# A change to a kernel

A Trainium2 kernel in raw Bass. Each change is traced through the code before it is run; then its result is given, and at the end why.

## The inputs

The reference program's inputs, by name, type and shape:

~~~text
x: float32 [2, 512, 128]
cond_1024: float32 [2, 128]
L0_cond_weight: float32 [128, 128]
L0_attn_w_qkv: float32 [384, 128]
L0_attn_w_out: float32 [128, 128]
L0_cond2_W_router: float32 [8, 256]
L0_cond2_router_bias: float32 [8]
L0_cond2_s_w1: float32 [2, 256, 128]
L0_cond2_s_w3: float32 [2, 256, 128]
L0_cond2_s_w2: float32 [2, 128, 256]
L0_cond2_r_w1: float32 [8, 128, 128]
L0_cond2_r_w2: float32 [8, 128, 128]
L0_ffn_W1: float32 [128, 32]
L0_ffn_b1: float32 [32]
L0_ffn_W2: float32 [32, 8]
L0_ffn_b2: float32 [8]
L0_ffn_Wa: float32 [8, 128, 512]
L0_ffn_Wb: float32 [8, 512, 128]
~~~

## The kernel

This version passes the check below. Parts that the changes do not touch are left out, as marked.

~~~python
import numpy as np
from contextlib import ExitStack
import concourse.bass as bass
from concourse import mybir
ALU = mybir.AluOpType
ACT = mybir.ActivationFunctionType
AX = mybir.AxisListType
F32 = mybir.dt.float32
F32R = mybir.dt.float32r
BF16 = mybir.dt.bfloat16
U32 = mybir.dt.uint32
P = 128
B, S, D = 2, 512, 128
NT = B * S
H, HD = 16, 8
HG = 4
NG = H // HG
GROUPS = B * NG
KB = S // P
VC = 2 * HD
MXU = 12
# ... lines 22 to 24 left out
EXPERTS, SHARED, HID_S, HID_R = 8, 2, 256, 128
ZONES, TOPZ, DFF, RH = 8, 3, 512, 32
MX_UNITS = [(0, (0, 1)), (0, (2, 3)), (1, (0, 1)), (1, (2, 3))] + \
           [(qb, (j,)) for qb in (2, 3) for j in range(HG)]
SH_UNITS = SHARED * HID_S // P
EXP_UNITS = SH_UNITS + EXPERTS
ZM = DFF // P
FFN_UNITS = TOPZ * ZM
E_TOTAL = B * EXP_UNITS
STEPS = B * TOPZ
UNITS = [u for b in range(B) for u in
         [("shared", b, i) for i in range(SH_UNITS)] + [("routed", b, e) for e in range(EXPERTS)]] + \
# ... lines 37 to 42 stand in the diff
C_SEL, C_ID, C_MASK, C_ONE, C_SELE = 0, 512, 640, 768, 1024
C_END = C_SELE + EXPERTS * P
W_OUT, W_R, W_RB, W_IOTA, W_Z1, W_Z2, W_B1, W_B2, W_ID = 0, 128, 144, 152, 160, 192, 200, 201, 209
W_END = W_ID + P
def f32_of(ap):
    return ap.bitcast(F32)
def spread(units, others):
    total = sum(c for c, _ in others)
    order, done, k = [], 0.0, 0
    for cost, what in others:
        while k < len(units) and done >= k * total / len(units):
            order.append(units[k])
            k += 1
        order.append(what)
        done += cost
    return order + units[k:]
def program(nc, io, scratch, out):
    ctx = ExitStack()
    with ctx:
        def sb(name, shape, dt=F32):
            return ctx.enter_context(nc.sbuf_tensor("t_" + name, shape, dt))
        def sem(name):
# ... lines 65 to 71 stand in the diff
        dvar = sb("dvar", [P, B])
        dexp = sb("dexp", [P, B])
        dinv = sb("dinv", [P, B])
        w_cond_sq = sb("w_cond_sq", [P, D])
        xT = sb("xT", [P, NT])
        small = sb("small", [P, W_END])
# ... lines 78 to 81 left out
        qk_hi = sb("qk_hi", [P, 2, S], F32R)
        q_mov = sb("q_mov", [P, 2, S], F32R)
        stacked = sb("stacked", [P, 2 * GROUPS, S], F32R)
        v_all = sb("v_all", [P, (GROUPS * KB * HG + 1) * VC])
# ... lines 86 to 95 left out
        up_hi = sb("up_hi", [P, UP_COLS], F32R)
        up_lo = sb("up_lo", [P, UP_COLS], F32R)
# ... lines 98 to 110 left out
        zone_b, x2 = flat[1][:, 0:8, :], flat[1][:, 8:10, :]
        x1_hi, x1_lo = stacked[:, 0:2, :], stacked[:, 2:4, :]
        x2_hi, x2_lo = stacked[:, 4:6, :], stacked[:, 6:8, :]
        zone_w = [stacked[:, 8:12, :], stacked[:, 12:16, :], k_pad[0][:], k_pad[1][:]]
        h_hi = [q_pad[0][:, r, :] for r in range(RING)]
        h_lo = [q_pad[1][:, r, :] for r in range(RING)]
        gates_t = [q_pad[b][:, RING, :] for b in range(B)]
        sel_e = sel[:].rearrange("p g t m -> p (g t) m")[:, 0:EXPERTS, :]
        act_out = [raw[:, r * S:(r + 1) * S] for r in range(RING)]
        hidden = [raw[:, (RING + r) * S:(RING + r + 1) * S] for r in range(RING)]
# ... lines 121 to 123 left out
        logit_neg, e_neg, e_one, sig, rank = (sb(x, shape_g) for x in ("logit_neg", "e_neg", "e_one", "sig", "rank"))
        top = sb("top", [P, B, KB, 8])
        top_i = sb("top_i", [P, B, KB, 8], U32)
        top_f = sb("top_f", [P, B, KB, 2])
        eq0, eq1, chosen, s_sel = (sb(x, shape_g) for x in ("eq0", "eq1", "chosen", "s_sel"))
        denom, okay, denom_e, inv_d, scale_s, scale_c = (
            sb(x, [P, B, KB]) for x in ("denom", "okay", "denom_e", "inv_d", "scale_s", "scale_c"))
        part_s, part_c, gate = (sb(x, shape_g) for x in ("part_s", "part_c", "gate"))
        gate_hl = sb("gate_hl", [P, B, KB, 2 * EXPERTS])
        euler = sb("euler", [P, KB, EXPERTS])
        pooled = sb("pooled", [P, B])
        hid = sb("hid", [RH, B])
# ... lines 136 to 157 left out
        (ld_cond, ld_x1, ld_proj, ld_rot, ld_const, ld_raw, ld_small, ld_zones,
# ... lines 159 to 163 left out
         sele_ready, gates_zero, logits, negated, expneg, gate_step, gate_ready, gateT_full, gateT_copied,
         up_full, act_done, silu_done, h_ready, hi_done, lo_done, down_done, x2_ready, x2_hi_ready, x2_lo_ready,
         x12_ready, z_hid, z_tanh, z_logit, z_step, z_diff, z_exp, z_w, z_bc, z_all, zone_hi, zone_lo, y_ready,
# ... lines 167 to 171 left out
        def cols(b):
            return slice(b * S, (b + 1) * S)
        def up_cols(kind, i):
            if kind == "shared":
                e, m = divmod(i, HID_S // P)
                return [(2 * e + t) * HID_S + m * P for t in range(2)]
# ... lines 178 to 183 stand in the diff
        @block.sync
        def _(sp):
            sp.dma_start(cond[:], io["condT"]).then_inc(ld_cond, 16)
            sp.dma_start(w_cond, io["L0_cond_weight"]).then_inc(ld_cond, 16)
# ... lines 188 to 190 left out
            sp.dma_start(p0[:, 0:2 * S], io["rotary"]).then_inc(ld_rot, 16)
# ... lines 192 to 194 left out
            sp.dma_start(small[:], io["small"]).then_inc(ld_small, 16)
            def pad_q(n):
                s = n % 2
                sp.wait_ge(rep_copied, 2 * n + 1)
                if n >= 2:
                    sp.wait_ge(mx_full, (n - 1) * MXU)
# ... lines 201 to 211 left out
            def store_sums(n):
                sp.wait_ge(pv_copied, n + 1)
# ... lines 214 to 248 left out
        def _(pool):
            G = nc.gpsimd
            for s in range(2):
                last = G.memset(max_pad[s][:], 0.0)
# ... lines 253 to 268 left out
            def split(k):
                hi, lo, c, at = chunks[k]
                if k == 0:
                    pool.wait_ge(ld_raw, 16)
                G.tensor_copy(hi[:, c:c + S], raw[:, at:at + S]).then_inc(w_hi, 1)
                pool.wait_ge(w_hi, k + 1)
                G.tensor_tensor(lo[:, c:c + S], raw[:, at:at + S], f32_of(hi[:, c:c + S]),
                                ALU.subtract).then_inc(w_lo, 1)
            split(0)
            for i in range(2):
                pool.wait_ge(rope_ready, 4 + 2 * i + 2)
                pool.wait_ge(lo_ready, 2)
                G.tensor_tensor(roped[:, i, :], rope_c[:, i, :], rope_s[:, i, :], ALU.add).then_inc(roped_ready, 1)
            for i in range(2):
                pool.wait_ge(hi_ready, 2 + i + 1)
                pool.wait_ge(rep_ready, 2 * NG)
                G.tensor_tensor(qk_lo[:, i, :], roped[:, i, :], f32_of(qk_hi[:, i, :]),
                                ALU.subtract).then_inc(lo_ready, 1)
            next_split = 1
            pool.wait_ge(rep_ready, 2 * GROUPS)
            G.memset(f32_of(sel_e), 0.0).then_inc(sele_zero, 1)
            for n in range(GROUPS):
                for c in range(3):
                    pool.wait_ge(exp_done, STU * n + 2 * c + 2)
                    for o in ((0,) if c < 2 else (0, 3 * P)):
                        tri = probs[n % 2][:, c, :, o:o + P]
                        last = G.affine_select(out=tri, in_=tri, compare_op=ALU.is_ge, fill=0.0, base=0,
                                               pattern=[[0, HG], [1, P]], channel_multiplier=-1)
                    last.then_inc(masked, 1)
                    if c == 2 and next_split < len(chunks):
                        split(next_split)
                        next_split += 1
                if n == GROUPS - 2:
# ... lines 302 to 310 stand in the diff
                G.tensor_tensor(x12[:, b, :], x1[:, cols(b)], x2[:, b, :], ALU.add).then_inc(x12_ready, 1)
                pool.wait_ge(z_diff, b + 1)
                G.tensor_tensor(zexp[:, b, :], euler[0:1, 0, 0:TOPZ], zdiff[:, b, :], ALU.pow).then_inc(z_exp, 1)
                pool.wait_ge(z_all, b + 1)
                if b == 0:
                    pool.wait_ge(ld_zones, 16 * 4)
                for k in range(TOPZ):
                    z = b * TOPZ + k
                    w = zone_w[z % ZSLOTS]
                    zone = G.value_load(zidx[0:1, b, k:k + 1], min_val=0, max_val=ZONES - 1)
                    if z >= ZSLOTS:
                        pool.wait_ge(down_done, E_TOTAL + ZM * (z - ZSLOTS + 1))
                    else:
                        pool.wait_ge(pv_full, GROUPS)
                    G.tensor_copy(w[:, 0, :], zone_a[:, bass.ds(zone, 1), :]).then_inc(zone_hi, 1)
                    G.tensor_tensor(w[:, 2, :], zone_b[:, bass.ds(zone, 1), :],
                                    zw_all[:, b, k:k + 1].broadcast_to([P, DFF]), ALU.mult).then_inc(zone_hi, 1)
        @block.vector
        def _(dve):
            V = nc.vector
            V.memset(f32_of(q_pad[0][:]), 0.0).then_inc(pad0_zero, 1)
            dve.wait_ge(ld_cond, 48)
            V.tensor_scalar(ys[:], cond[:], float(np.float32(1.0) / np.sqrt(np.float32(D))), None,
                            ALU.mult).then_inc(ys_ready, 1)
            dve.wait_ge(ys_ready, 1)
            V.tensor_scalar(xs[:, 0, :], xT[:, cols(0)], ys[:, 0:1], None, ALU.mult).then_inc(xs_ready, 1)
            V.tensor_tensor(ys_sq[:], ys[:], ys[:], ALU.mult).then_inc(ys_ready, 1)
            dve.wait_ge(dsum_ready, 1)
            V.tensor_scalar(dvar[:], QM[:, 0:B], 1e-8, None, ALU.add).then_inc(dvar_ready, 1)
# ... lines 340 to 349 left out
            def reduce_max(n, u):
                s = n % 2
                qb, heads = MX_UNITS[u]
                width = P * (qb + 1)
                dve.wait_ge(mx_full, MXU * n + u + 1)
                src = MX[:, u % 2, :]
                if len(heads) == 2:
                    src = src.rearrange("p (h k) -> p h k", h=2)
                    out_ = neg_max[s][:, qb, heads[0]:heads[0] + 2]
                    V.tensor_reduce(out_, src[:, :, 0:width], AX.X, ALU.max, negate=True).then_inc(mx_reduced, 1)
                else:
                    out_ = neg_max[s][:, qb, heads[0]:heads[0] + 1]
                    V.tensor_reduce(out_, src[:, 0:width], AX.X, ALU.max, negate=True).then_inc(mx_reduced, 1)
            def place_max(n):
                s = n % 2
                dve.wait_ge(mx_reduced, MXU * (n + 1))
                if n >= 2:
                    dve.wait_ge(qm_full, n - 1)
                else:
                    dve.wait_ge(pads_early, 1)
                V.tensor_copy(max_pad[s][:, :, :, 0], neg_max[s][:]).then_inc(mhi_ready, 1)
                dve.wait_ge(mhi_ready, n + 1)
                V.tensor_tensor(max_pad[s][:, :, :, 1], neg_max[s][:], max_pad[s][:, :, :, 0],
                                ALU.subtract).then_inc(m_ready, 1)
            modulate(0)
            dve.wait_ge(ld_rot, 16)
            for i in range(2):
                rotate(0, i)
                dve.wait_ge(rope_ready, 2 * i + 2)
                V.tensor_tensor(roped[:, i, :], rope_c[:, i, :], rope_s[:, i, :], ALU.add).then_inc(roped_ready, 1)
                if i == 0:
                    dve.wait_ge(ld_x1, 16)
                    V.tensor_scalar(xs[:, 1, :], xT[:, cols(1)], ys[:, 1:2], None, ALU.mult).then_inc(xs_ready, 1)
                dve.wait_ge(hi_ready, i + 1)
                V.tensor_tensor(qk_lo[:, i, :], roped[:, i, :], f32_of(qk_hi[:, i, :]),
                                ALU.subtract).then_inc(lo_ready, 1)
            modulate(1)
            for n in range(2):
                for u in range(MXU):
                    reduce_max(n, u)
# ... lines 390 to 399 stand in the diff
                done = b * P + (part + 1) * P // parts
                V.reciprocal(packed_sum[:, c], packed_sum[:, c]).then_inc(inv_ready, P // parts)
                if part == parts - 1:
                    dve.wait_ge(inv_ready, done)
                    V.tensor_tensor(packed_out[:], packed_out[:], packed_sum[:], ALU.mult).then_inc(onorm_ready, 1)
            def residual(b):
                dve.wait_ge(proj_ready, b + 1)
                bank = psum[:, 0, :] if b == 0 else MISC
                V.tensor_tensor(x1[:, cols(b)], bank, xT[:, cols(b)], ALU.add).then_inc(x1_ready, 1)
            def x1_low(b):
                dve.wait_ge(x1_hi_ready, b + 1)
                V.tensor_tensor(x1_lo[:, b, :], x1[:, cols(b)], f32_of(x1_hi[:, b, :]),
# ... lines 412 to 460 stand in the diff
                ins.then_inc(z_step, 1)
                dve.wait_ge(z_step, zsteps[0])
            def choose_zones(b):
                dve.wait_ge(z_logit, b + 1)
                zstep(V.tensor_tensor(zl[:, b, :], MISC[0:1, 72:80], small[0:1, W_B2:W_B2 + ZONES], ALU.add))
                zstep(V.max(ztop[:, b, :], zl[:, b, :]))
                V.max_index(zidx[:, b, :], ztop[:, b, :], zl[:, b, :])
                V.tensor_scalar(zdiff[:, b, :], ztop[:, b, 0:TOPZ], ztop[:, b, 0:1], None,
                                ALU.subtract).then_inc(z_diff, 1)
            def weigh_zones(b):
                dve.wait_ge(z_exp, b + 1)
                zstep(V.tensor_reduce(zsum[:, b:b + 1], zexp[:, b, :], AX.X, ALU.add))
                zstep(V.reciprocal(zinv[:, b:b + 1], zsum[:, b:b + 1]))
                V.tensor_scalar(zw[:, b, :], zexp[:, b, :], zinv[:, b:b + 1], None, ALU.mult).then_inc(z_w, 1)
            def spread_weights(b):
                dve.wait_ge(z_bc, b + 1)
                V.tensor_copy(zw_all[:, b, :], MISC[:, 80:80 + TOPZ]).then_inc(z_all, 1)
            def zone_weights_lo(z):
# ... lines 479 to 481 left out
                zone = V.value_load(zidx[0:1, b, k:k + 1], min_val=0, max_val=ZONES - 1)
                dve.wait_ge(zone_hi, 2 * z + 2)
                if z >= ZSLOTS:
                    dve.wait_ge(down_done, E_TOTAL + ZM * (z - ZSLOTS + 1))
                dve.wait_ge(z_all, b + 1)
                V.tensor_tensor(w[:, 1, :], zone_a[:, bass.ds(zone, 1), :], f32_of(w[:, 0, :]), ALU.subtract)
                V.scalar_tensor_tensor(w[:, 3, :], zone_b[:, bass.ds(zone, 1), :], zw_all[:, b, k:k + 1],
                                       f32_of(w[:, 2, :]), ALU.mult, ALU.subtract).then_inc(zone_lo, 1)
            n_silu = [0]
            def finish_hidden(i):
                kind, b, w = UNITS[i]
                r = i % RING
                if kind == "zone":
                    return
                dve.wait_ge(act_done, i + 1)
# ... lines 497 to 503 stand in the diff
                    V.scalar_tensor_tensor(silu, act_out[r], 1.0, pair[:, 0, :], ALU.add,
                                           ALU.mult).then_inc(silu_done, 1)
                    n_silu[0] += 1
                    dve.wait_ge(silu_done, n_silu[0])
                    V.tensor_tensor(hidden[r], silu, pair[:, 1, :], ALU.mult).then_inc(h_ready, 1)
                else:
                    V.tensor_tensor(hidden[r], act_out[r], pair[:, 1, :], ALU.mult).then_inc(h_ready, 1)
            def hidden_lo(i):
                r = i % RING
                src_ = act_out[r] if UNITS[i][0] == "zone" else hidden[r]
                dve.wait_ge(hi_done, i + 1)
                if i >= RING:
                    dve.wait_ge(down_done, i - RING + 1)
                V.tensor_tensor(h_lo[r], src_, f32_of(h_hi[r]), ALU.subtract).then_inc(lo_done, 1)
            def x2_low(b):
                dve.wait_ge(x2_hi_ready, b + 1)
                V.tensor_tensor(x2_lo[:, b, :], x2[:, b, :], f32_of(x2_hi[:, b, :]),
                                ALU.subtract).then_inc(x2_lo_ready, 1)
            def add_residual(b):
# ... lines 523 to 545 stand in the diff
                extras.setdefault(at, []).append(lambda z=z: zone_weights_lo(z))
            extras.setdefault(E_TOTAL + FFN_UNITS + 1, []).append(lambda: add_residual(0))
            for i in range(N_UNITS + 1):
                if i < N_UNITS:
# ... lines 550 to 552 left out
                run(extras, i)
            add_residual(1)
        @block.scalar
        def _(act):
            A = nc.scalar
# ... lines 558 to 563 left out
            A.copy(mask_b[:], consts[:, C_MASK:C_ONE]).then_inc(const_ready, 1)
            def take_hi(b, i):
# ... lines 566 to 568 left out
                A.copy(qk_hi[:, i, :], roped[:, i, :]).then_inc(hi_ready, 1)
# ... lines 570 to 578 left out
            def copy_stacked(w):
                i = w % 2
                act.wait_ge(rep_ready, w + 1)
                if i == 0:
                    A.copy(stacked[:, w, :], ST[:, w % 4, :]).then_inc(rep_copied, 1)
                else:
                    A.activation(stacked[:, w, :], ST[:, w % 4, :], ACT.Identity,
                                 bias=consts[:, C_ONE:C_ONE + 1]).then_inc(rep_copied, 1)
            def exp(n, u):
                s = n % 2
                c, h2 = divmod(u, 2)
                act.wait_ge(st_full, STU * n + u + 1)
                if n >= 2 and u == 0:
                    act.wait_ge(pv_full, n - 1)
                w = (BANK, 3 * P, BANK)[c]
                A.activation(probs[s][:, c, 2 * h2:2 * h2 + 2, 0:w],
                             ST[:, 2 * (u % 2):2 * (u % 2) + 2, 0:w], ACT.Exp,
                             scale=float(1.0 / np.sqrt(np.float32(HD)))).then_inc(exp_done, 1)
            def copy_qm(n):
                act.wait_ge(qm_full, n + 1)
                A.copy(q_mov[:, n % 2, :], QM).then_inc(qm_copied, 1)
            def copy_pv(n):
                act.wait_ge(pv_full, n + 1)
                if n >= 2:
                    act.wait_ge(stored[n % 2], 16 * (n // 2))
                A.copy(o_sb[n % 2][:], PV).then_inc(pv_copied, 1)
# ... lines 605 to 610 stand in the diff
                copy_stacked(w)
            A.copy(ident_r[:], consts[:, C_ID:C_MASK]).then_inc(const_ready, 1)
            copy_v(0)
# ... lines 614 to 618 left out
            for w in range(2 * NG, 2 * GROUPS):
                copy_stacked(w)
            copy_qm(0)
            act.wait_ge(sele_zero, 1)
            A.copy(sel_e[0:2 * EXPERTS, :, :],
# ... lines 624 to 696 stand in the diff
            T = nc.tensor
            pe.wait_ge(pads_early, 1)
            warm = max_pad[0][:].rearrange("p a b c -> p (a b c)")
            for _ in range(WARM):
                T.matmul(ST[:, 0, :], warm[:, 0:P], warm, start=True, stop=True)
            pe.wait_ge(ys_ready, 1)
            pe.wait_ge(xs_ready, 1)
            T.matmul(PV, w_cond, xs[:, 0, :], start=True, stop=True).then_inc(cond_ready, 1)
            pe.wait_ge(ys_ready, 2)
            pe.wait_ge(sq_ready, 2)
            T.matmul(QM[:, 0:B], w_cond_sq[:], ys_sq[:], start=True, stop=True).then_inc(dsum_ready, 1)
            def modulate(b):
                pe.wait_ge(xs_ready, b + 1)
                pe.wait_ge(dvar_ready, 1)
                T.matmul(psum[:, 6 + b, :], w_cond, xs[:, b, :], start=True, stop=True).then_inc(cond_ready, 1)
# ... lines 712 to 720 left out
            def project_v(b):
                if b == 0:
                    pe.wait_ge(xc_ready, 2)
                else:
                    pe.wait_ge(v_copied, KB)
                for kb in range(KB):
                    last = T.matmul(QM[:, kb * P:(kb + 1) * P], xc[:, b, kb * P:(kb + 1) * P],
# ... lines 728 to 742 left out
            def scores_for_max(n, u):
# ... lines 744 to 751 left out
                for i, j in enumerate(heads):
# ... lines 753 to 756 left out
                    last = T.matmul(diag, mask_b[:], ident_b[:], start=False, stop=True, skip_group_check=True)
                last.then_inc(mx_full, 1)
            def lay_max_under_q(n):
# ... lines 760 to 766 left out
                for qb in range(KB):
                    last = T.matmul(QM[:, qb * P:(qb + 1) * P],
# ... lines 769 to 771 left out
            def scores_for_exp(n, u, i):
# ... lines 773 to 783 left out
                bank = ST[:, 2 * (u % 2) + i, :]
                q = q_mov[:, s, :]
                if c == 0:
                    last = T.matmul(bank, k_pad[s][:, j, 0:P], q, start=True, stop=True)
                elif c == 1:
                    last = T.matmul(bank[:, 0:3 * P], k_pad[s][:, j, P:2 * P], q[:, P:S], start=True, stop=True)
                else:
                    T.matmul(bank[:, 0:2 * P], k_pad[s][:, j, 2 * P:3 * P], q[:, 2 * P:S], start=True, stop=True)
                    last = T.matmul(bank[:, 2 * P:S], k_pad[s][:, j, 3 * P:S], q[:, 2 * P:S], start=True, stop=True)
                if i == 1:
                    last.then_inc(st_full, 1)
            def weigh_v(n, kb):
# ... lines 796 to 803 left out
                for j in range(HG):
                    v0 = ((n * KB + kb) * HG + j) * VC
                    last = T.matmul(PV[32 * j:32 * j + 32, S - w:S], v_all[:, v0:v0 + 32],
                                    probs[n % 2][:, c, j, o:o + w], start=(kb == 0), stop=(kb == KB - 1),
                                    skip_group_check=True)
                if kb == 3:
                    last.then_inc(pv_full, 1)
# ... lines 811 to 824 left out
            for k in range(2 * MXU):
                scores_for_max(k // MXU, k % MXU)
# ... lines 827 to 829 left out
                    scores_for_exp(0, u, i)
            def project_out(b):
                pe.wait_ge(onorm_ready, b + 1)
# ... lines 833 to 840 stand in the diff
                pe.wait_ge(temb_ready, B)
                pe.wait_ge(x1_ready, b + 1)
                bank = psum[:, 1, :] if b == 0 else MISC
                for t in range(KB):
                    o = bank[:, t * EXPERTS:(t + 1) * EXPERTS]
                    T.matmul(o, x1[:, b * S + t * P:b * S + (t + 1) * P], small[:, W_R:W_R + EXPERTS],
                             start=True, stop=False)
                    last = T.matmul(o, temb[:, b, :], small[:, W_R + EXPERTS:W_R + 2 * EXPERTS],
                                    start=False, stop=True)
                last.then_inc(logits, 1)
            def three(o, hi, lo, x_hi, x_lo, start, stop):
                T.matmul(o, hi, x_hi, start=start, stop=False)
                T.matmul(o, lo, x_hi, start=False, stop=False)
                return T.matmul(o, hi, x_lo, start=False, stop=stop)
            def up(i):
# ... lines 856 to 864 stand in the diff
                        pe.wait_ge(h_ready, i - RING + 1)
                    else:
                        pe.wait_ge(act_done, i - RING + 1)
                if kind == "zone":
                    z, m = b * TOPZ + w // ZM, w % ZM
                    if w == 0:
                        pe.wait_ge(x2_lo_ready, b + 1)
                    if m == 0:
                        pe.wait_ge(zone_hi, 2 * z + 2)
# ... lines 874 to 891 stand in the diff
                r = i % RING
                pe.wait_ge(lo_done, i + 1)
                first = w == 0 and kind != "routed"
# ... lines 895 to 901 stand in the diff
                        pe.wait_ge(x2_ready, B)
                    else:
                        pe.wait_ge(y_ready, b)
                if kind == "zone":
                    z, m = b * TOPZ + w // ZM, w % ZM
                    c = slice(m * P, (m + 1) * P)
                    hi, lo = zone_w[z % ZSLOTS][:, 2, c], zone_w[z % ZSLOTS][:, 3, c]
                else:
                    c = dn_col(kind, w)
                    hi, lo = dn_hi[:, c:c + D], dn_lo[:, c:c + D]
# ... lines 912 to 920 stand in the diff
                pe.wait_ge(x2_ready, b + 1)
                if b == 0:
                    pe.wait_ge(gateT_copied, B)
                else:
                    pe.wait_ge(z_all, b)
                T.matmul(MISC[0:RH, 64:65], small[:, W_Z1:W_Z1 + RH], pooled[:, b:b + 1],
                         start=True, stop=True).then_inc(z_hid, 1)
            def zone_logits(b):
                pe.wait_ge(z_tanh, b + 1)
                T.matmul(MISC[0:1, 72:80], hid[:, b:b + 1], small[0:RH, W_Z2:W_Z2 + ZONES],
                         start=True, stop=True).then_inc(z_logit, 1)
            def zone_spread(b):
                pe.wait_ge(z_w, b + 1)
                T.matmul(MISC[:, 80:80 + TOPZ], ones_row[:], zw[:, b, :], start=True, stop=True).then_inc(z_bc, 1)
            for n in range(GROUPS):
                def ex(n_, u):
                    cost = (0.21, 0.16, 0.21)[u // 2]
                    return [(cost, lambda i=i: scores_for_exp(n_, u, i)) for i in range(2)] if n_ < GROUPS else []
                def pv(kb):
                    return [((0.9, 0.7, 0.5, 0.25)[kb], lambda: weigh_v(n, kb))]
                others = ex(n, 2) + ex(n, 3)
                if n + 1 < GROUPS:
# ... lines 943 to 967 stand in the diff
    for j in range(HG):
        for d in range(HD):
            src = j * HD + d
# ... lines 971 to 979 left out
    for e in range(EXPERTS):
# ... lines 981 to 991 left out
def laid_out(inputs):
# ... lines 993 to 995 left out
    small = np.zeros((P, W_END), np.float32)
# ... lines 997 to 1007 left out
    up = np.stack([a["L0_cond2_s_w1"], a["L0_cond2_s_w3"]], axis=1)
# ... lines 1009 to 1029 left out
~~~

## The check

Each version is built for the chip and then run in the instruction-level simulator with its race detector on. The run must end, and the outputs must be finite and agree with the reference within bounds. A version can fail by a data race, a semaphore race, a deadlock, NaN or inf, wrong values, a read of memory that it has not written, or a refusal by the build. The simulator fills memory that was never written with NaN and refuses most reads of bytes that still belong to an earlier tile.

## Change 1, to the kernel above

~~~diff
--- before.py
+++ after.py
@@ -37,6 +37,7 @@
         [("zone", b, i) for b in range(B) for i in range(FFN_UNITS)]
 N_UNITS = len(UNITS)
 RING = 3
+LAG = 3
 ZSLOTS = 4
 UP_COLS = SHARED * 2 * HID_S + EXPERTS * HID_R
 DN_COLS = (SH_UNITS + EXPERTS) * D
@@ -65,7 +66,7 @@
             return ctx.enter_context(nc.semaphore(name))
         psum = ctx.enter_context(nc.psum_tensor("psum", [P, 8, BANK], F32))
         MX, ST, PV, QM = psum[:, 0:2, :], psum[:, 2:6, :], psum[:, 6, :], psum[:, 7, :]
-        OUT, MISC = psum[:, 6, :], psum[:, 7, :]
+        OUT, MISC = psum[:, 7, :], psum[:, 6, :]
         cond = sb("cond", [P, B])
         ys = sb("ys", [P, B])
         ys_sq = sb("ys_sq", [P, B])
@@ -178,6 +179,9 @@
             return [SHARED * 2 * HID_S + i * P]
         def dn_col(kind, i):
             return i * D if kind == "shared" else (SH_UNITS + i) * D
+        def pair_of(i):
+            r = 0 if i < SH_UNITS else i % RING
+            return psum[:, 2 * r:2 * r + 2, :]
         def run(extras, i):
             for what in extras.get(i, []):
                 what()
@@ -302,9 +306,8 @@
                     for b in range(B):
                         pool.wait_ge(mx_full, GROUPS * MXU)
                         G.memset(f32_of(gates_t[b]), 0.0).then_inc(gates_zero, 1)
-            for b in range(B):
-                pool.wait_ge(negated, b + 1)
-                G.tensor_tensor(e_neg[:, b], euler[:], logit_neg[:, b], ALU.pow).then_inc(expneg, 1)
+            pool.wait_ge(negated, 1)
+            G.tensor_tensor(e_neg[:, 1], euler[:], logit_neg[:, 1], ALU.pow).then_inc(expneg, 1)
             for b in range(B):
                 pool.wait_ge(x1_ready, b + 1)
                 pool.wait_ge(x2_ready, b + 1)
@@ -390,10 +393,6 @@
                     if (n, u) in ((0, 9), (0, 11)):
                         rotate(1, (u - 9) // 2)
                 place_max(n)
-            for n in range(2, GROUPS):
-                for u in range(MXU):
-                    reduce_max(n, u)
-                place_max(n)
             def normalise(b, part, parts):
                 c = slice(part * S // parts, (part + 1) * S // parts)
                 dve.wait_ge(packed, 32 * (b + 1))
@@ -412,49 +411,52 @@
                                 ALU.subtract).then_inc(x1_lo_ready, 1)
             def negate_logits(b):
                 dve.wait_ge(logits, b + 1)
-                bank = psum[:, 1, 0:KB * EXPERTS] if b == 0 else MISC[:, 0:KB * EXPERTS]
-                V.tensor_scalar(logit_neg[:, b], bank.rearrange("p (t e) -> p t e", t=KB), -1.0, None,
+                V.tensor_scalar(logit_neg[:, b], MISC[:, 0:KB * EXPERTS].rearrange("p (t e) -> p t e", t=KB), -1.0, None,
                                 ALU.mult).then_inc(negated, 1)
             steps = [0]
             def step(ins):
                 steps[0] += 1
                 ins.then_inc(gate_step, 1)
                 dve.wait_ge(gate_step, steps[0])
-            def gates(b):
-                dve.wait_ge(expneg, b + 1)
+            def gates(b, part):
                 sg, ch = sig[:, b], chosen[:, b]
-                step(V.tensor_scalar(e_one[:, b], e_neg[:, b], 1.0, None, ALU.add))
-                step(V.reciprocal(sg, e_one[:, b]))
-                bias = small[:, W_RB:W_RB + EXPERTS].unsqueeze(1).broadcast_to([P, KB, EXPERTS])
-                step(V.tensor_tensor(rank[:, b], sg, bias, ALU.add))
-                for t in range(KB):
-                    last = V.max(top[:, b, t, :], rank[:, b, t, :])
-                step(last)
-                for t in range(KB):
-                    last = V.max_index(top_i[:, b, t, :], top[:, b, t, :], rank[:, b, t, :])
-                step(last)
-                step(V.tensor_copy(top_f[:, b], top_i[:, b, :, 0:2]))
-                iota = small[:, W_IOTA:W_IOTA + EXPERTS].unsqueeze(1).broadcast_to([P, KB, EXPERTS])
-                for o, eq in ((0, eq0), (1, eq1)):
-                    last = V.tensor_tensor(eq[:, b], iota,
-                                           top_f[:, b, :, o:o + 1].broadcast_to([P, KB, EXPERTS]), ALU.is_equal)
-                step(last)
-                step(V.tensor_tensor(ch, eq0[:, b], eq1[:, b], ALU.add))
-                step(V.tensor_tensor(s_sel[:, b], ch, sg, ALU.mult))
-                step(V.tensor_reduce(denom[:, b], s_sel[:, b], AX.X, ALU.add))
-                V.tensor_scalar(okay[:, b], denom[:, b], 1e-9, None, ALU.is_gt)
-                step(V.tensor_scalar(denom_e[:, b], denom[:, b], 1e-9, None, ALU.add))
-                V.tensor_scalar(scale_c[:, b], okay[:, b], -2.0, 2.0, ALU.mult, ALU.add)
-                step(V.reciprocal(inv_d[:, b], denom_e[:, b]))
-                step(V.scalar_tensor_tensor(scale_s[:, b], inv_d[:, b], 4.0, okay[:, b], ALU.mult, ALU.mult))
-                V.tensor_tensor(part_s[:, b], s_sel[:, b],
-                                scale_s[:, b].unsqueeze(2).broadcast_to([P, KB, EXPERTS]), ALU.mult)
-                step(V.tensor_tensor(part_c[:, b], ch,
-                                     scale_c[:, b].unsqueeze(2).broadcast_to([P, KB, EXPERTS]), ALU.mult))
-                step(V.tensor_tensor(gate[:, b], part_s[:, b], part_c[:, b], ALU.add))
-                step(V.tensor_copy(gate_hl[:, b, :, 0:EXPERTS].bitcast(F32R), gate[:, b]))
-                V.tensor_tensor(gate_hl[:, b, :, EXPERTS:], gate[:, b], gate_hl[:, b, :, 0:EXPERTS],
-                                ALU.subtract).then_inc(gate_ready, 1)
+                if part == 0:
+                    dve.wait_ge(expneg, b + 1)
+                    step(V.tensor_scalar(e_one[:, b], e_neg[:, b], 1.0, None, ALU.add))
+                    step(V.reciprocal(sg, e_one[:, b]))
+                    bias = small[:, W_RB:W_RB + EXPERTS].unsqueeze(1).broadcast_to([P, KB, EXPERTS])
+                    step(V.tensor_tensor(rank[:, b], sg, bias, ALU.add))
+                    for t in range(KB):
+                        last = V.max(top[:, b, t, :], rank[:, b, t, :])
+                    step(last)
+                elif part == 1:
+                    for t in range(KB):
+                        last = V.max_index(top_i[:, b, t, :], top[:, b, t, :], rank[:, b, t, :])
+                    step(last)
+                    step(V.tensor_copy(top_f[:, b], top_i[:, b, :, 0:2]))
+                    iota = small[:, W_IOTA:W_IOTA + EXPERTS].unsqueeze(1).broadcast_to([P, KB, EXPERTS])
+                    for o, eq in ((0, eq0), (1, eq1)):
+                        last = V.tensor_tensor(eq[:, b], iota,
+                                               top_f[:, b, :, o:o + 1].broadcast_to([P, KB, EXPERTS]), ALU.is_equal)
+                    step(last)
+                elif part == 2:
+                    step(V.tensor_tensor(ch, eq0[:, b], eq1[:, b], ALU.add))
+                    step(V.tensor_tensor(s_sel[:, b], ch, sg, ALU.mult))
+                    step(V.tensor_reduce(denom[:, b], s_sel[:, b], AX.X, ALU.add))
+                    V.tensor_scalar(okay[:, b], denom[:, b], 1e-9, None, ALU.is_gt)
+                    step(V.tensor_scalar(denom_e[:, b], denom[:, b], 1e-9, None, ALU.add))
+                    V.tensor_scalar(scale_c[:, b], okay[:, b], -2.0, 2.0, ALU.mult, ALU.add)
+                    step(V.reciprocal(inv_d[:, b], denom_e[:, b]))
+                else:
+                    step(V.scalar_tensor_tensor(scale_s[:, b], inv_d[:, b], 4.0, okay[:, b], ALU.mult, ALU.mult))
+                    V.tensor_tensor(part_s[:, b], s_sel[:, b],
+                                    scale_s[:, b].unsqueeze(2).broadcast_to([P, KB, EXPERTS]), ALU.mult)
+                    step(V.tensor_tensor(part_c[:, b], ch,
+                                         scale_c[:, b].unsqueeze(2).broadcast_to([P, KB, EXPERTS]), ALU.mult))
+                    step(V.tensor_tensor(gate[:, b], part_s[:, b], part_c[:, b], ALU.add))
+                    step(V.tensor_copy(gate_hl[:, b, :, 0:EXPERTS].bitcast(F32R), gate[:, b]))
+                    V.tensor_tensor(gate_hl[:, b, :, EXPERTS:], gate[:, b], gate_hl[:, b, :, 0:EXPERTS],
+                                    ALU.subtract).then_inc(gate_ready, 1)
             zsteps = [0]
             def zstep(ins):
                 zsteps[0] += 1
@@ -497,7 +499,7 @@
                 if i >= RING:
                     dve.wait_ge(hi_done, i - RING + 1)
                     dve.wait_ge(lo_done, i - RING + 1)
-                pair = psum[:, 2 * r:2 * r + 2, :]
+                pair = pair_of(i)
                 if kind == "shared":
                     if i:
                         dve.wait_ge(h_ready, i)
@@ -523,23 +525,29 @@
                 dve.wait_ge(down_done, E_TOTAL + (b + 1) * FFN_UNITS)
                 dve.wait_ge(x12_ready, b + 1)
                 V.tensor_tensor(y[:, b, :], OUT, x12[:, b, :], ALU.add).then_inc(y_ready, 1)
+            for n in range(2, GROUPS):
+                for u in range(MXU):
+                    reduce_max(n, u)
+                    if n == GROUPS - 1 and u % 3 != 2:
+                        normalise(0, u // 3 * 2 + u % 3, 8)
+                place_max(n)
             dve.wait_ge(ld_small, 16)
             for b in range(B):
                 V.tensor_copy(temb[:, b, :], cond[:, b:b + 1].broadcast_to([P, P])).then_inc(temb_ready, 1)
-            normalise(0, 0, 1)
             residual(0)
             x1_low(0)
-            negate_logits(0)
             dve.wait_ge(w_lo, len(range(0, UP_COLS, S)) + len(range(0, DN_COLS, S)))
+            for part in range(4):
+                gates(0, part)
             extras = {i: [(lambda i=i: normalise(1, i - 4, 4))] for i in range(4, 8)}
-            extras[0] = [lambda: gates(0)]
             extras[8] = [lambda: residual(1)]
             extras[9] = [lambda: x1_low(1)]
             extras[10] = [lambda: negate_logits(1)]
-            extras[11] = [lambda: gates(1)]
+            for part in range(4):
+                extras[13 + part] = [lambda part=part: gates(1, part)]
             for b in range(B):
                 o = EXP_UNITS * (b + 1)
-                for at, what in ((1, x2_low), (5, choose_zones), (6, weigh_zones), (8, spread_weights)):
+                for at, what in ((2, x2_low), (6, choose_zones), (7, weigh_zones), (9, spread_weights)):
                     extras.setdefault(o + at, []).append(lambda b=b, what=what: what(b))
             for z, at in enumerate((EXP_UNITS + 10, EXP_UNITS + 12, EXP_UNITS + 14, E_TOTAL + 10, E_TOTAL + 13,
                                     E_TOTAL + 15)):
@@ -605,6 +613,54 @@
             def x1_high(b):
                 act.wait_ge(x1_ready, b + 1)
                 A.copy(x1_hi[:, b, :], x1[:, cols(b)]).then_inc(x1_hi_ready, 1)
+            def activate(i):
+                kind, b, w = UNITS[i]
+                r = i % RING
+                act.wait_ge(up_full, i + 1)
+                if i == 0:
+                    act.wait_ge(w_lo, (UP_COLS + DN_COLS) // S)
+                if i >= RING:
+                    if UNITS[i - RING][0] != "zone":
+                        act.wait_ge(h_ready, i - RING + 1)
+                    else:
+                        act.wait_ge(lo_done, i - RING + 1)
+                if kind == "shared":
+                    func, scale = ACT.Tanh, 0.5
+                elif kind == "routed":
+                    func, scale = ACT.Gelu, 1.0
+                else:
+                    func, scale = ACT.Gelu_apprx_tanh, 1.0
+                A.activation(act_out[r], pair_of(i)[:, 0, :], func, scale=scale).then_inc(act_done, 1)
+            def hidden_hi(i):
+                r = i % RING
+                if UNITS[i][0] == "zone":
+                    src_ = act_out[r]
+                    act.wait_ge(act_done, i + 1)
+                else:
+                    src_ = hidden[r]
+                    act.wait_ge(h_ready, i + 1)
+                if i >= RING:
+                    act.wait_ge(down_done, i - RING + 1)
+                    act.wait_ge(lo_done, i - RING + 1)
+                A.copy(h_hi[r], src_).then_inc(hi_done, 1)
+            def gates_t_copy(b):
+                act.wait_ge(gateT_full, b + 1)
+                act.wait_ge(gates_zero, B)
+                A.copy(gates_t[b][0:2 * EXPERTS, :], psum[0:2 * EXPERTS, 7 - b, :]).then_inc(gateT_copied, 1)
+            def finish_experts(b):
+                act.wait_ge(down_done, EXP_UNITS * (b + 1))
+                A.activation(x2[:, b, :], OUT, ACT.Identity, scale=1.0 / 16.0,
+                             accum_out=pooled[:, b:b + 1]).then_inc(x2_ready, 1)
+                act.wait_ge(x2_ready, b + 1)
+                A.copy(x2_hi[:, b, :], x2[:, b, :]).then_inc(x2_hi_ready, 1)
+            def router_tanh(b):
+                act.wait_ge(z_hid, b + 1)
+                A.activation(hid[:, b:b + 1], MISC[0:RH, 64:65], ACT.Tanh, scale=1.0 / S,
+                             bias=small[0:RH, W_B1:W_B1 + 1]).then_inc(z_tanh, 1)
+            def exp_of_minus_logits():
+                act.wait_ge(logits, 1)
+                A.activation(e_neg[:, 0], psum[:, 1, 0:KB * EXPERTS].rearrange("p (t e) -> p t e", t=KB), ACT.Exp,
+                             scale=-1.0).then_inc(expneg, 1)
             take_hi(0, 0)
             take_hi(0, 1)
             for w in range(4):
@@ -624,73 +680,46 @@
                    consts[0:2 * EXPERTS, C_SELE:C_END].rearrange("p (e m) -> p e m", e=EXPERTS)).then_inc(sele_ready, 1)
             exp(0, 0)
             exp(0, 1)
-            for n in range(GROUPS):
+            for n in range(GROUPS - 1):
                 exp(n, 2)
                 exp(n, 3)
-                if n + 1 < GROUPS:
-                    copy_qm(n + 1)
+                if n == GROUPS - 2:
+                    x1_high(0)
+                copy_qm(n + 1)
                 exp(n, 4)
                 exp(n, 5)
-                if n + 1 < GROUPS:
-                    exp(n + 1, 0)
-                    exp(n + 1, 1)
-                else:
-                    x1_high(0)
+                if n == GROUPS - 2:
+                    exp_of_minus_logits()
+                exp(n + 1, 0)
+                exp(n + 1, 1)
+                if n == GROUPS - 2:
+                    activate(0)
                 copy_pv(n)
-            def activate(i):
-                kind, b, w = UNITS[i]
-                r = i % RING
-                act.wait_ge(up_full, i + 1)
-                if i == 0:
-                    act.wait_ge(w_lo, (UP_COLS + DN_COLS) // S)
-                if i >= RING:
-                    if UNITS[i - RING][0] != "zone":
-                        act.wait_ge(h_ready, i - RING + 1)
-                    else:
-                        act.wait_ge(lo_done, i - RING + 1)
-                if kind == "shared":
-                    func, scale = ACT.Tanh, 0.5
-                elif kind == "routed":
-                    func, scale = ACT.Gelu, 1.0
-                else:
-                    func, scale = ACT.Gelu_apprx_tanh, 1.0
-                A.activation(act_out[r], psum[:, 2 * r, :], func, scale=scale).then_inc(act_done, 1)
-            def hidden_hi(i):
-                r = i % RING
-                if UNITS[i][0] == "zone":
-                    src_ = act_out[r]
-                    act.wait_ge(act_done, i + 1)
-                else:
-                    src_ = hidden[r]
-                    act.wait_ge(h_ready, i + 1)
-                if i >= RING:
-                    act.wait_ge(down_done, i - RING + 1)
-                    act.wait_ge(lo_done, i - RING + 1)
-                A.copy(h_hi[r], src_).then_inc(hi_done, 1)
-            def gates_t_copy(b):
-                act.wait_ge(gateT_full, b + 1)
-                act.wait_ge(gates_zero, B)
-                A.copy(gates_t[b][0:2 * EXPERTS, :], MISC[0:2 * EXPERTS, :]).then_inc(gateT_copied, 1)
-            def finish_experts(b):
-                act.wait_ge(down_done, EXP_UNITS * (b + 1))
-                A.activation(x2[:, b, :], OUT, ACT.Identity, scale=1.0 / 16.0,
-                             accum_out=pooled[:, b:b + 1]).then_inc(x2_ready, 1)
-                act.wait_ge(x2_ready, b + 1)
-                A.copy(x2_hi[:, b, :], x2[:, b, :]).then_inc(x2_hi_ready, 1)
-            def router_tanh(b):
-                act.wait_ge(z_hid, b + 1)
-                A.activation(hid[:, b:b + 1], MISC[0:RH, 64:65], ACT.Tanh, scale=1.0 / S,
-                             bias=small[0:RH, W_B1:W_B1 + 1]).then_inc(z_tanh, 1)
-            extras = {3: [lambda: gates_t_copy(0)], 9: [lambda: x1_high(1)], 13: [lambda: gates_t_copy(1)]}
+            exp(n + 1, 2)
+            hidden_hi(0)
+            exp(n + 1, 3)
+            exp(n + 1, 4)
+            activate(1)
+            exp(n + 1, 5)
+            hidden_hi(1)
+            gates_t_copy(0)
+            activate(2)
+            copy_pv(n + 1)
+            hidden_hi(2)
+            extras = {9: [lambda: x1_high(1)], 16: [lambda: gates_t_copy(1)]}
             for b in range(B):
                 o = EXP_UNITS * (b + 1)
-                extras.setdefault(o, []).append(lambda b=b: finish_experts(b))
-                extras.setdefault(o + 3, []).append(lambda b=b: router_tanh(b))
-            for i in range(N_UNITS + 1):
-                if i < N_UNITS:
-                    activate(i)
-                if i:
-                    hidden_hi(i - 1)
+                extras.setdefault(o + 1, []).append(lambda b=b: finish_experts(b))
+                extras.setdefault(o + 4, []).append(lambda b=b: router_tanh(b))
+            for i in range(3, N_UNITS):
+                activate(i)
+                if UNITS[i][0] != "zone":
+                    if i > 3:
+                        hidden_hi(i - 1)
+                else:
+                    if UNITS[i - 1][0] != "zone":
+                        hidden_hi(i - 1)
+                    hidden_hi(i)
                 run(extras, i)
         @block.tensor
         def _(pe):
@@ -833,8 +862,6 @@
                 pe.wait_ge(ld_small, 16)
                 if b == 0:
                     pe.wait_ge(mx_reduced, GROUPS * MXU)
-                else:
-                    pe.wait_ge(gateT_copied, 1)
                 T.matmul(psum[:, 0, :] if b == 0 else MISC, small[:, W_OUT:W_OUT + D], packed_out[:],
                          start=True, stop=True).then_inc(proj_ready, 1)
             def route_experts(b):
@@ -856,9 +883,11 @@
                 kind, b, w = UNITS[i]
                 r = i % RING
                 if i == 0:
-                    pe.wait_ge(negated, 1)
+                    pe.wait_ge(expneg, 1)
                     pe.wait_ge(w_lo, (UP_COLS + DN_COLS) // S)
-                elif i < RING:
+                elif i < SH_UNITS:
+                    pe.wait_ge(h_ready, i)
+                elif i < SH_UNITS + RING - 1:
                     pe.wait_ge(exp_done, GROUPS * STU)
                 else:
                     if UNITS[i - RING][0] != "zone":
@@ -874,18 +903,18 @@
                         pe.wait_ge(zone_lo, z + 1)
                     c = slice(m * P, (m + 1) * P)
                     zw_ = zone_w[z % ZSLOTS]
-                    last = three(psum[:, 2 * r, :], zw_[:, 0, c], zw_[:, 1, c], x2_hi[:, b, :], x2_lo[:, b, :], True, True)
+                    last = three(pair_of(i)[:, 0, :], zw_[:, 0, c], zw_[:, 1, c], x2_hi[:, b, :], x2_lo[:, b, :], True, True)
                 else:
                     if w == 0 and kind == "shared":
                         pe.wait_ge(x1_lo_ready, b + 1)
                     for t, c in enumerate(up_cols(kind, w)):
-                        last = three(psum[:, 2 * r + t, :], up_hi[:, c:c + P], up_lo[:, c:c + P],
+                        last = three(pair_of(i)[:, t, :], up_hi[:, c:c + P], up_lo[:, c:c + P],
                                      x1_hi[:, b, :], x1_lo[:, b, :], True, True)
                     if kind == "routed":
                         if w == 0:
                             pe.wait_ge(gateT_copied, b + 1)
                             pe.wait_ge(sele_ready, 1)
-                        last = T.matmul(psum[:, 2 * r + 1, :], sel_e[:, w, :], gates_t[b], start=True, stop=True)
+                        last = T.matmul(pair_of(i)[:, 1, :], sel_e[:, w, :], gates_t[b], start=True, stop=True)
                 last.then_inc(up_full, 1)
             def down(i):
                 kind, b, w = UNITS[i]
@@ -895,7 +924,7 @@
                 final = i + 1 == N_UNITS or (UNITS[i + 1][2] == 0 and UNITS[i + 1][0] != "routed")
                 if first:
                     if i == 0:
-                        pe.wait_ge(pv_copied, GROUPS)
+                        pe.wait_ge(gateT_copied, 1)
                     elif kind == "shared":
                         pe.wait_ge(x2_ready, b)
                     elif b == 0:
@@ -912,9 +941,10 @@
                 three(OUT, hi, lo, h_hi[r], h_lo[r], first, final).then_inc(down_done, 1)
             def transpose_gates(b):
                 pe.wait_ge(gate_ready, b + 1)
-                pe.wait_ge(negated, b + 1)
+                if b == 0:
+                    pe.wait_ge(qm_copied, GROUPS)
                 for t in range(KB):
-                    last = T.transpose(MISC[0:2 * EXPERTS, t * P:(t + 1) * P], gate_hl[:, b, t, :],
+                    last = T.transpose(psum[:, 7 - b, :][0:2 * EXPERTS, t * P:(t + 1) * P], gate_hl[:, b, t, :],
                                        small[:, W_ID:W_ID + P])
                 last.then_inc(gateT_full, 1)
             def zone_hidden(b):
@@ -943,25 +973,27 @@
                     others.append((0.43, lambda: lay_max_under_q(n + 1)))
                 others += ex(n, 4) + pv(0) + ex(n, 5) + ex(n + 1, 0) + pv(1) + ex(n + 1, 1) + pv(2) + pv(3)
                 if n == GROUPS - 2:
-                    others.append((0.9, lambda: project_out(0)))
+                    others.insert(4, (0.9, lambda: project_out(0)))
+                    others.insert(10, (0.9, lambda: route_experts(0)))
+                    others.insert(-2, (1.3, lambda: up(0)))
                 if n == GROUPS - 1:
-                    others.insert(-3, (0.9, lambda: route_experts(0)))
-                    others.insert(-2, (1.3, lambda: up(0)))
+                    others.insert(7, (1.3, lambda: up(1)))
+                    others.insert(-3, (0.2, lambda: transpose_gates(0)))
+                    others.insert(-1, (1.3, lambda: up(2)))
                 units = [lambda u=u: scores_for_max(n + 2, u) for u in range(MXU)] if n + 2 < GROUPS else []
                 for what in spread(units, others):
                     what()
-            extras = {4: [lambda: transpose_gates(0)], 8: [lambda: project_out(1)], 9: [lambda: route_experts(1)],
-                      13: [lambda: transpose_gates(1)]}
+            extras = {9: [lambda: project_out(1)], 10: [lambda: route_experts(1)],
+                      16: [lambda: transpose_gates(1)]}
             for b in range(B):
-                o = EXP_UNITS * (b + 1) + 2
+                o = EXP_UNITS * (b + 1) + 3
                 for at, what in ((1, zone_hidden), (2, zone_logits), (5, zone_spread)):
                     extras.setdefault(o + at, []).append(lambda b=b, what=what: what(b))
-            for i in range(1, N_UNITS + 2):
+            for i in range(3, N_UNITS + LAG):
                 run(extras, i)
                 if i < N_UNITS:
                     up(i)
-                if i >= 2:
-                    down(i - 2)
+                down(i - LAG)
 WARM = 10
 def host_constants():
     pattern = np.zeros((4, 32, P), np.float32)
~~~

### Trace

1. The diff, hunk by hunk.
 - `LAG = 3` is new.
 - `OUT, MISC` swap: OUT becomes bank 7 (QM), MISC becomes bank 6 (PV).
 - `pair_of(i)`: units 0-3 use banks 0-1, later units use pair `i % RING`.
 - Pool raises `e_neg` only for b = 1, on `negated >= 1`.
 - DVE: the `reduce_max` loop for n >= 2 moves down and carries `normalise(0, ..., 8)`. `negate_logits` reads MISC. `gates` splits into four parts. `finish_hidden` uses `pair_of`. The extras shift, with `gates(1, part)` at keys 13-16 and the `x2_low` group one later.
 - ACT: helpers move up. `exp_of_minus_logits` writes `e_neg[:, 0]`. The last two groups interleave units 0-2. The unit loop starts at 3, with `gates_t_copy(1)` at key 16.
 - PE: `project_out` loses a wait. `up`, `down` and `transpose_gates` change waits and banks. Group 6 and 7 insertions change. The final loop starts at 3 with `down(i - LAG)`, and `transpose_gates(1)` sits at key 16.

2. Constants. SH_UNITS = 2*256/128 = 4, EXP_UNITS = 12, E_TOTAL = 24, FFN_UNITS = 12, N_UNITS = 48. Units 0-3 are shared b=0, 4-11 routed b=0, 12-15 shared b=1, 16-23 routed b=1, 24-47 zone.

3. Are the banks of `pair_of` free at each `up`? Units 1, 2, 3 wait `h_ready >= i`, which the preceding unit's last DVE read of banks 0-1 raises. Units 4 and 5 take banks 2-3 and 4-5 after `exp_done >= 48`, the last read of ST. Unit 6 returns to banks 0-1 with `h_ready >= 4`, so unit 3 has been read. Unit 7 waits `h_ready >= 5`, for unit 4. No overlap appears.

4. Bank 1 before unit 0: `route_experts(0)` writes it, `exp_of_minus_logits` waits `logits >= 1`, reads it and raises `expneg`. `up(0)` waits `expneg >= 1` and, through `x1_lo_ready`, follows `residual(0)`, which read bank 0. Closed.

5. Can the other increment of `expneg` meet these waits? Pool's increment needs `negated`, raised only by `negate_logits(1)`. That call follows `gates(0, ...)` in the DVE stream and needs `route_experts(1)`, after `up(0)` in the PE stream. The value 1 is therefore always ACT's.

6. Swapped banks. `transpose_gates(0)` writes bank 7 after `qm_copied >= 8`. `down(0)` writes OUT in bank 7 after `gateT_copied >= 1`, hence after ACT's read. `project_out(1)` writes bank 6. It waits `onorm_ready >= 2`, and `normalise(1)` waits on `packed`, fed by the stored PV copies; the lines that load `packed` are left out. `transpose_gates(1)` in bank 6 follows `gate_ready >= 2`, which lies behind `negated`, so the logits have been read.

7. Interleaving in groups 6 and 7. In group 6 PE's list becomes ex2 (two entries), ex3 (two), `project_out(0)`, `lay_max`, ex4 (two), pv0, ex5a, `route_experts(0)`, ex5b, and so on, with `up(0)` before pv2. ACT runs exp(6,2), exp(6,3), `x1_high(0)`, which needs `residual(0)`. DVE reaches that after group 7's reductions, whose scores PE emitted during n = 5. `normalise(0, u//3*2 + u%3, 8)` gets parts 0..7 from u = 0,1,3,4,6,7,9,10, with 16 increments each, 128 at the end. In group 7 `up(1)` needs `h_ready >= 1` and `up(2)` needs `h_ready >= 2`. ACT's `activate(0)` and `activate(1)` precede any ACT wait that depends on those ups. Pool's seven splits end in group 5. The order advances.

8. LAG with the ring of three: PE issues `up(i)`, then `down(i-3)`. `up(14)` needs `h_ready >= 12`, not `down(11)`. `finish_experts(0)`, at ACT key 13, waits `down_done >= 12`, supplied by PE at i = 14 after `up(14)`. `down(12)` at i = 15 waits `x2_ready >= 1`. No cycle here.

9. Trip i = 16, where three schedules meet. Does PE need something that ACT supplies only after `up(16)`? Unit 16 is ("routed", 1, 0), so `up(16)` reaches `pe.wait_ge(gateT_copied, b + 1)` with value 2. The second increment of `gateT_copied` comes from `gates_t_copy(1)`, whose only call is `16: [lambda: gates_t_copy(1)]` on ACT. The ACT loop runs `activate(i)`, then `hidden_hi(i - 1)`, then `run(extras, i)`. At i = 16 `activate(16)` comes first and executes `act.wait_ge(up_full, i + 1)`, that is `up_full >= 17`. One increment per unit comes from `last.then_inc(up_full, 1)`, so 17 needs `up(16)` to finish. `up(16)` waits for `gateT_copied` 2, and the increment sits behind `activate(16)` in ACT's stream. The cycle is closed.

10. Could an earlier copy break it? The call before the loop is `gates_t_copy(0)` only, giving `gateT_copied` = 1. No other line raises that semaphore in the printed code. Keys 3-15 on ACT hold `x1_high(1)` at 9 and `finish_experts(0)` at 13. The Trainium skill's overview says each engine has its own instruction stream and program counter and that they synchronize only through semaphores; in these in-order streams ACT cannot pass its wait to reach the copy.

11. PE is held even sooner in that trip. Its key 16 list holds `transpose_gates(1)` and then `zone_hidden(0)` (12 + 3 + 1 = 16), which for b = 0 also waits `gateT_copied >= 2`, before `up(16)` is issued.

12. The DVE side: `transpose_gates(1)` waits `gate_ready >= 2`, raised by `gates(1, 3)` at DVE key 16. `run(extras, i)` stands after lines 550-552, left out. If `finish_hidden(16)` is among them, its `act_done >= 17` closes a second cycle of the same kind. The verdict does not need it, since steps 9 and 10 use printed lines only.

13. Before the change the copy stood at ACT key 13 and the transposes at PE key 13, so `activate(13)` needed only shared `up(13)`, which reads no gates. Moving both to 16, the first routed unit of b = 1, removed that slack.

14. Weighing: banks, `expneg` and the early interleaving close in steps 3-8. The cycle at unit 16 is met on every schedule, since it rests on stream order and counts alone. PE should stand at a `gateT_copied` wait (or at `gate_ready` just before it) and ACT at `up_full >= 17` for ever. The forecast is a deadlock.

Verdict before the run: it deadlocks (chance of passing: 3 in 100).

### Result

The version deadlocked.

~~~text
DeadlockException: Deadlock detected!
simulate(): machine quiescent with 14 timeline(s) still parked — deadlock:
  Core 0: DVE waits for ACT, ACT waits for PE, PE waits for DVE.
  Core 0: DVE is stuck at I-959 (EventSemaphore, just before kernel.py:512): act_done (Sem163) is 16 and must be >= 17. ACT I-1591 (Activation, kernel.py:633) would add 1, but comes 1 instruction after I-1590, where ACT is stuck; 31 more instructions would add to it.
  Core 0: ACT is stuck at I-1590 (EventSemaphore, just before kernel.py:633): up_full (Sem162) is 16 and must be >= 17. PE I-2908 (Matmult, kernel.py:917) would add 1, but comes 10 instructions after I-2895, where PE is stuck; 31 more instructions would add to it.
  Core 0: PE is stuck at I-2895 (Matmult, kernel.py:947): gate_ready (Sem159) is 1 and must be >= 2. DVE I-973 (TensorTensor, kernel.py:458) would add 1, but comes 9 instructions after I-959, where DVE is stuck.
  Core 0: SP is stuck at I-188 (DMACopy, kernel.py:250): y_ready (Sem184) is 0 and must be >= 1. DVE I-1210 (TensorTensor, kernel.py:527) wo
~~~

## Trying a fix

Steps 9 and 12 found this: `up_full` and `act_done` stand at 16, needing 17. The message parks PE at step 11's transpose, `gate_ready` 1 of 2. Both the last gates part and `gates_t_copy(1)` must precede trip 16; moving keys on DVE and ACT supplies that.

~~~diff
--- before.py
+++ after.py
@@ -545,5 +545,5 @@
             extras[10] = [lambda: negate_logits(1)]
             for part in range(4):
-                extras[13 + part] = [lambda part=part: gates(1, part)]
+                extras[12 + part] = [lambda part=part: gates(1, part)]
             for b in range(B):
                 o = EXP_UNITS * (b + 1)
@@ -707,5 +707,5 @@
             copy_pv(n + 1)
             hidden_hi(2)
-            extras = {9: [lambda: x1_high(1)], 16: [lambda: gates_t_copy(1)]}
+            extras = {9: [lambda: x1_high(1)], 15: [lambda: gates_t_copy(1)]}
             for b in range(B):
                 o = EXP_UNITS * (b + 1)
~~~

DVE ends `gates(1, 3)` at key 15, needing only `up(15)`. PE transposes at key 16 before `up(16)`, and ACT copies at key 15 before `activate(16)`. `negate_logits(1)` at key 10 still precedes the parts, and `down(12)` needs nothing from trip 16. The zone trips, which the first fault hid, close when counted with `LAG` 3: `add_residual(0)` at key 37 needs `down(35)` from PE trip 38, which does not wait for it. Left-out lines remain the risk. Chance of passing: 87 in 100.

The patched version passed the check.

The run confirms that the patched version passes the check; it was not run on a chip. The patch cures the fault; neither move was tested alone. It spends one slot between `negate_logits(1)` and the gates. Running both key-16 calls before that trip's waits would also do, so "must precede trip 16" is too strong. "needing only `up(15)`" holds for PE's stream alone: the gates also wait for Pool's increment of `expneg`. The DVE order was guessed from left-out lines.

## Why change 1 failed

Rule, from the code and the message: a wait in an in-order stream cannot be met by an increment behind a wait that depends on it. Before the change `extras[11]` for the gates, and key 13 for transposes and copy, kept both increments ahead. A chip would likely hang too (not run): the Trainium skill's overview page says engines synchronize only through semaphores, and its hang page lists unsatisfiable waits as a cause.

The trace in hindsight. The forecast was right, but the cycle it rested on, through `gateT_copied` and ACT's copy, is not the one reported. Step 11 placed PE's stop correctly; step 12, relying on left-out lines, named the DVE wait and set it aside, and the message confirms it.

Step 7 is false in "`activate(0)` and `activate(1)` precede any ACT wait that depends on those ups": `activate(1)` itself waits for `up_full >= 2`, which `up(1)` raises. Step 9 reads the wait inside `up(16)` rightly, but the run never gets there: PE stops earlier, at the transpose, as step 11 sees. Step 13 is false in "needed only shared `up(13)`": `up(13)` stood behind `transpose_gates(1)`, hence behind the gates at DVE key 11. Its "Moving both to 16" omits the DVE move from 11 to a last part at 16. The patched version has neither circle.

To carry over. When work is moved between numbered slots on several in-order engine streams, check for each slot whether extras run before or after that slot's own waits, and trace every producer-consumer pair at the shared index.
